# A change to a kernel

A Trainium2 kernel in raw Bass. Each change is traced through the code before it is run; then its result is given, and at the end why.

## The inputs

The reference program's inputs, by name, type and shape:

~~~text
x: float32 [6250, 96]
src: int32 [100000]
dst: int32 [100000]
edge_attr_32: float32 [100000, 32]
edge_weight: float32 [100000]
L0_gnn_mW1: float32 [128, 96]
L0_gnn_mb1: float32 [96]
L0_gnn_mW2: float32 [96, 96]
L0_gnn_mb2: float32 [96]
L0_gnn_gW1: float32 [128, 96]
L0_gnn_gb1: float32 [96]
L0_gnn_gW2: float32 [96, 1]
L0_gnn_gb2: float32 [1]
L0_gnn_uW1: float32 [192, 96]
L0_gnn_ub1: float32 [96]
L0_gnn_uW2: float32 [96, 96]
L0_gnn_ub2: float32 [96]
L0_gnn_ln_g: float32 [96]
L0_gnn_ln_b: float32 [96]
L1_gnn_W: float32 [96, 96]
L1_gnn_b: float32 [96]
~~~

## The kernel

This version passes the check below. Parts that the changes do not touch are left out, as marked.

~~~python
import concourse.bass as bass
from concourse import mybir
from contextlib import ExitStack
P = 128
N, E = 6250, 100000
ND, ED = 96, 32
TG = 8
GE = TG * P
TURNS = -(-E // (2 * GE))
NG = 2 * TURNS
NT = NG * TG
NB = -(-N // P)
NP = NB * P
W = 80
NW = -(-NP // W)
AW = NP + 2 * W
VC = ND + 2
HC = 2 * ND
SLOTS = 8
ROUNDS = NG // SLOTS
LEFT = NG % SLOTS
LAG = 2
LAST = 4
REST = NT - -(-E // P)
SQUASH_AFTER = (0, 3)
WD = 12
HH = -(-NB // 2)
HW = HH * WD
TW = TG * WD
TURN = 5
MIXED = NG // TURN * TURN
DENSE = [g for g in range(MIXED) if g % TURN in (0, 3)]
GATHERED = [g for g in range(NG) if g not in DENSE]
ND2 = len(DENSE) // 2
DT = len(DENSE) * TG
WCH = 26
EPS = 1e-5
ROOT_SEED = float(0x5F3759DF)
def second_pass():
    made, waiting = {}, None
    for g in range(NG):
        if g in DENSE:
            waiting = g
        else:
            made[g] = [g] if waiting is None else [g, waiting]
            waiting = None
    order = [g for at in sorted(made) for g in made[at]]
    place = {g: n for n, g in enumerate(order)}
    added_at = {g: at + 1 for at in made for g in made[at]}
    parts = []
    for b in [0] + list(range(1, NB, 2)):
        n = 1 if b == 0 else 2
        needs = range(min(2 * (b + n - 1) + 3, NG))
        parts.append((b, n, max(added_at[g] for g in needs), max(place[g] for g in needs) + 1))
    return made, place, parts
MADE, PLACE, PARTS = second_pass()
assert ND + ED == P and NB == TURNS and SLOTS % 2 == 0 and LEFT == 2
def gnn_kernel(nc, t, out):
    fp32, i32, bf16 = mybir.dt.float32, mybir.dt.int32, mybir.dt.bfloat16
    ALU = mybir.AluOpType
    ACT = mybir.ActivationFunctionType
    AX = mybir.AxisListType.X
    ds = bass.ds
    x1s_table = nc.dram_tensor("x1s_table", [NP, ND], fp32, kind="Internal").ap()
    ctx = ExitStack()
    with ctx:
        def sb(name, shape, dt=fp32):
            return ctx.enter_context(nc.sbuf_tensor(name, shape, dt))
        def sem(name):
            return ctx.enter_context(nc.semaphore(name))
        ident = sb("ident", [P, P])
        before = sb("before", [P, NG])
# ... lines 73 to 106 left out
        steer = sb("steer", [1, 3 * NG + 1], i32)
        dst_i = sb("dst_i", [P, NT], i32)
        dst_rel = sb("dst_rel", [P, NT])
        weight = sb("weight", [P, NT])
# ... lines 111 to 116 left out
        acc1 = sb("acc1", [VC, AW])
        idx = sb("idx", [P, NT], i32)
        rows = [sb(f"rows{v}", [P, TG, ND]) for v in range(SLOTS)]
# ... lines 120 to 124 left out
        hot_place = edges_1[:, 0:TG * 2 * HW].rearrange("p (k c) -> p k c", k=2 * TG)
        hot_low = edges_1[:, TG * 2 * HW:TG * (2 * HW + P)].rearrange("p (k c) -> p k c", k=TG)
        hot = [sb(f"hot{u}", [P, TG, W]) for u in range(2)]
# ... lines 128 to 130 left out
        lo8 = sb("lo8", [NG, TG])
# ... lines 132 to 135 left out
        is_dense = sb("is_dense", [NG, 1])
        spread8 = sb("spread8", [NG, DT])
        node8 = sb("node8", [NG, TG, WD])
        node_of = sb("node_of", [TW, NG])
        src_low = sb("src_low", [P, DT])
        cell = sb("cell", [P, DT, 2])
        sum_rows = [sb(f"sum_rows{u}", [TW, ND]) for u in range(2)]
        hot_node = [sb(f"hot_node{u}", [TW, W]) for u in range(2)]
        far_rel = sb("far_rel", [P, TG])
        far_hot = sb("far_hot", [P, TG, W])
        agg_t = sb("agg_t", [ND, 2 * P])
        upd_t = sb("upd_t", [ND + 1, 2 * P])
        wsum = sb("wsum", [P, 2 * P])
        h = sb("h", [P, LAST, ND])
# ... lines 150 to 160 left out
        def psum(name):
            return ctx.enter_context(nc.psum_tensor(name, [P, 512], fp32))
        def psum_pair(name):
            return ctx.enter_context(nc.psum_tensor(name, [P, 2, 512], fp32))
# ... lines 165 to 167 left out
        ps_win = psum("ps_win")
        ps_fix = psum("ps_fix")
        ps_bt = psum("ps_bt")
        ps_bn = psum("ps_bn")
        places_ps = ps_fix[:, 0:HW]
# ... lines 173 to 212 left out
        s_xstc = sem("s_xstc")
        s_xsw = sem("s_xsw")
        s_rows2 = [sem(f"s_rows2{v}") for v in range(SLOTS)]
        s_hot2 = sem("s_hot2")
        s_win2 = [sem(f"s_win2{u}") for u in range(2)]
        s_acc2 = sem("s_acc2")
        s_hot_d = sem("s_hot_d")
        s_hot_n = sem("s_hot_n")
        s_cells = sem("s_cells")
        s_cellc = sem("s_cellc")
        s_rowsum = sem("s_rowsum")
        s_rowsumc = sem("s_rowsumc")
        s_far_hot2 = sem("s_far_hot2")
# ... lines 226 to 230 left out
        s_out = sem("s_out")
        def at(eng, place):
            return place if isinstance(place, int) else eng.snap(place)
        def wait(eng, s, count):
            if not isinstance(count, int) or count > 0:
                eng.wait_ge(s, count)
        def run_pass(eng, step_fn, block_a=None, block_b=None, even=None, odd=None, ahead=False, end=None, close=None, finish=None, usual=None):
            def second_part(b):
                if block_b is not None:
                    block_b(b)
            def beside(g):
                lag = even if g % 2 == 0 else odd
                return None if lag is None or g // 2 < lag else g // 2 - lag
            if ahead:
                step_fn(0, 0, True, None)
                eng.wait_ge(s_steer, 1)
            first = 1 if ahead else 0
            hard = eng.value_load(steer[0:1, 3 * NG:3 * NG + 1], min_val=0, max_val=NG * NW)
            with eng.If(hard < 1):
                if usual is not None:
                    usual()
                else:
                    for g in range(first, NG):
                        step_fn(g // SLOTS, g % SLOTS, True, beside(g))
                if end is not None:
                    end()
            with eng.Else():
                for v in range(first, SLOTS):
                    step_fn(0, v, False, None)
                with eng.Fori(1, ROUNDS) as k:
                    for v in range(SLOTS):
                        step_fn(k, v, False, None)
                for v in range(LEFT):
                    step_fn(ROUNDS, v, False, None)
                if close is not None:
                    close()
                if block_a is not None:
                    block_a(0)
                    with eng.Fori(1, NB) as b:
                        block_a(b)
                        second_part(b - 1)
                    second_part(NB - 1)
                if finish is not None:
                    finish()
        def group_rows(k, v):
            last = isinstance(k, int) and SLOTS * k + v == NG - 1
            return 16 * (TG * (k + 1) - (REST if last else 0))
        def spaced(items):
            return items + [None] * (TG // 2 - len(items))
# ... lines 280 to 282 left out
        def flat(ap):
            return ap.rearrange("p a b -> p (a b)")
        WTS = [(w1[:, 0:ND], t["mW1"]), (w1[:, ND:HC], t["gW1"]),
# ... lines 286 to 298 left out
        def _(sp):
            sp.dma_start(idx[:, 0:IDX_FIRST], t["src_t"][:, 0:IDX_FIRST]).then_inc(s_idx[0], 16)
            sp.dma_start(dst_rows[:, :], t["dst_rows"]).then_inc(s_win_in, 16)
            sp.dma_start(feat[0][ND:P, :], edge_view[:, 0, :]).then_inc(s_edge[0], 16)
            for dst, src in WTS[:N_W1]:
                sp.dma_start(dst, src).then_inc(s_w1, 16)
            sp.dma_start(idx[:, IDX_FIRST:NT], t["src_t"][:, IDX_FIRST:NT]).then_inc(s_idx[1], 16)
            sp.dma_start(dst_i[:, :], t["dst_t"]).then_inc(s_dst, 16)
            sp.dma_start(weight[:, :], t["weight_t"]).then_inc(s_dst, 16)
            for dst, src in WTS[N_W1:]:
                sp.dma_start(dst, src).then_inc(s_wts, 16)
            sp.dma_start(feat[1][ND:P, :], edge_view[:, 1, :]).then_inc(s_edge[1], 16)
            sp.dma_start(x_t[:, :], t["x_t"]).then_inc(s_nodes, 16)
            sp.dma_start(x_nat[:, :, :], t["x_nat"].rearrange("(b p) c -> p b c", p=P)).then_inc(s_nodes, 16)
            def end1():
                for m in range(1, LAST, 2):
                    sp.wait_ge(s_xs, NB - LAST + m + 1)
                    sp.dma_start(x1s_view[:, NB - LAST + m, :], x_nat[:, NB - LAST + m, :]).then_inc(s_xsw, 16)
                for first, n, _, _ in PARTS:
                    for m in range(n):
                        sp.wait_ge(s_y, first + m + 1)
                        sp.dma_start(out_view[:, first + m, :], y[:, m, :]).then_inc(s_out, 16)
            sp.wait_ge(s_steer, 1)
            hard = sp.value_load(steer[0:1, 3 * NG:3 * NG + 1], min_val=0, max_val=NG * NW)
            with sp.If(hard < 1):
                end1()
        @block.gpsimd
        def _(pool):
            def gathers(g, slot, table, rows_sem):
                last = g == NG - 1
                for k in range(TG - (REST if last else 0)):
                    nc.gpsimd.indirect_dma_start(
                        out=rows[slot][:, k, :], out_offset=None, in_=table,
                        in_offset=bass.IndirectOffsetOnAxis(ap=idx[:, TG * g + k:TG * g + k + 1], axis=0)).then_inc(
                            rows_sem[slot], 16)
            def const(ins):
                ins.then_inc(s_const, 1)
                return 1
            n_const = 0
            pool.wait_ge(s_idx[0], 16)
            gathers(0, 0, t["x_nat"], s_rows)
            n_const += const(nc.gpsimd.memset(ident[:, :], 0.0))
            n_const += const(nc.gpsimd.memset(ones[:, :], 1.0))
            n_const += const(nc.gpsimd.memset(ones_b[:, :], 1.0))
            n_const += const(nc.gpsimd.iota(iota_i[:, :], [[1, HW]], base=0, channel_multiplier=0))
            n_const += const(nc.gpsimd.iota(win_i[:, :], [[W, NW]], base=0, channel_multiplier=0))
            n_const += const(nc.gpsimd.iota(due_i[:, :], [[0, 1]], base=-P // 2, channel_multiplier=P // 2))
            pool.wait_ge(s_const, n_const)
            n_const += const(nc.gpsimd.affine_select(out=ident[:, :], in_=ident[:, :], compare_op=ALU.not_equal, fill=1.0,
                                                     base=0, pattern=[[-1, P]], channel_multiplier=1))
            n_const += const(nc.gpsimd.affine_select(out=before[:, :], in_=ones[:, 0:NG], compare_op=ALU.is_gt, fill=0.0,
                                                     base=0, pattern=[[1, NG]], channel_multiplier=-1))
            n_const += const(nc.gpsimd.affine_select(out=pick_w[:, :], in_=ones[:, 0:1], compare_op=ALU.is_gt, fill=0.0,
                                                     base=-ND, pattern=[[0, 1]], channel_multiplier=1))
            assert n_const == N_CONST
            for g in range(1, NG):
                if TG * g == IDX_FIRST:
                    pool.wait_ge(s_idx[1], 16)
                if g >= SLOTS:
                    pool.wait_ge(s_xt, 2 * (g - SLOTS) + 2)
                gathers(g, g % SLOTS, t["x_nat"], s_rows)
            pool.wait_ge(s_steer, 1)
            hard = pool.value_load(steer[0:1, 3 * NG:3 * NG + 1], min_val=0, max_val=NG * NW)
            pool.wait_ge(s_xt, 2 * NG)
            with pool.If(hard < 1):
                pool.wait_ge(s_xsw, 16 * NB)
                for i, g in enumerate(GATHERED):
                    if i >= SLOTS:
                        pool.wait_ge(s_acc2, PLACE[GATHERED[i - SLOTS]] + 1)
                    gathers(g, i % SLOTS, x1s_table, s_rows2)
            with pool.Else():
                pool.wait_ge(s_xsw, 16 * NB)
                for g in range(NG):
                    if g >= SLOTS:
                        pool.wait_ge(s_acc2, g - SLOTS + 1)
                    gathers(g, g % SLOTS, x1s_table, s_rows2)
        @block.tensor
        def _(pe):
# ... lines 377 to 399 left out
            def window1(g, u, easy):
                pe.wait_ge(s_vals, g + 1)
                window(g, u, easy, vals[u], VC, s_acc, s_win, s_far_hot, s_far_win)
            def transposes(k, v):
                g = SLOTS * k + v
                pe.wait_ge(s_rows[v], group_rows(k, v))
                for m in range(TG):
                    if m % 4 == 0:
                        wait(pe, s_feat, 2 * g - 1 + m // 4)
                    mm = nc.tensor.transpose(ps_xt[m // 4][0:ND, P * (m % 4):P * (m % 4 + 1)], rows[v][:, m, :], ident[:, :])
                    if m % 4 == 3:
                        mm.then_inc(s_xt, 1)
# ... lines 412 to 442 left out
            def place(b):
                if isinstance(b, int) and b > NB - LAST:
                    return b - (NB - LAST), NB - LAST
                return 0, b
            def agg(b, n, added, copied):
                pe.wait_ge(s_acc, added)
                if isinstance(b, int) and b == 0:
                    pe.wait_ge(s_wts, WTS_LANDED)
                    pe.wait_ge(s_nodes, 32)
                    pe.wait_ge(s_fill, 1)
                wait(pe, s_xstc, copied)
                nc.tensor.matmul(ps_bt[0:ND, 0:P * n], mw2[:, :], acc1[0:ND + 1, ds(P * b, P * n)],
                                 start=True, stop=True).then_inc(s_agg, n)
            def upd_in(b, n, slot, read):
                pe.wait_ge(s_aggc, b + n)
                nc.tensor.matmul(ps_bt[0:ND, P * n:2 * P * n], uw1x[:, :], x_t[:, ds(P * b, P * n)], start=True, stop=False)
                nc.tensor.matmul(ps_bt[0:ND, P * n:2 * P * n], uw1a[:, :], agg_t[:, 0:P * n],
                                 start=False, stop=True).then_inc(s_upre, n)
                wait(pe, s_updr, read)
                pe.wait_ge(s_wsum, b + n)
                for m in range(n):
                    nc.tensor.matmul(ps_bn[:, VC * (slot + m) + ND:VC * (slot + m) + ND + 1], wsum[ND:VC, P * m:P * (m + 1)],
                                     pick_w[ND:VC, :], start=True, stop=True)
            def upd_out(b, n, slot):
                pe.wait_ge(s_ugelu, b + n)
                for m in range(n):
                    nc.tensor.matmul(ps_bn[:, VC * (slot + m):VC * (slot + m) + ND], upd_t[:, P * m:P * (m + 1)], uw2[:, :],
                                     start=True, stop=True).then_inc(s_upd, 1)
            def block1a(b):
                agg(b, 1, NG, b - 1)
                upd_in(b, 1, 0, b)
                upd_out(b, 1, 0)
            def close1():
                window1(NG - 2, 0, False)
                window1(NG - 1, 1, False)
            def end1():
                window1(NG - 2, 0, True)
                window1(NG - 1, 1, True)
                agg(NB - 2, 2, NG, NB - LAST - 1)
                upd_in(NB - 2, 2, *place(NB - 2))
                upd_out(NB - 2, 2, place(NB - 2)[0])
                block1b(NB - LAST - 1)
                pe.wait_ge(s_xstc, NB - LAST)
                pe.wait_ge(s_xs, NB)
                for m in range(LAST):
                    nc.tensor.transpose(ps_bt[0:ND, P * m:P * (m + 1)], x_nat[:, NB - LAST + m, :], ident[:, :]).then_inc(s_xst, 1)
            def block1b(b, easy=True):
                wait(pe, s_xstc, b)
                pe.wait_ge(s_xs, b + 1)
                nc.tensor.transpose(ps_bt[0:ND, 2 * P:3 * P], x_nat[:, b, :] if easy else xs[:, :], ident[:, :]).then_inc(s_xst, 1)
            run_pass(pe, step1, block1a, lambda b: block1b(b, False), ahead=True, even=LAG + 3, odd=LAG, end=end1, close=close1)
            def step2(k, v, easy, b):
                g, u = SLOTS * k + v, v % 2
                pe.wait_ge(s_rows2[v], group_rows(k, v))
                pe.wait_ge(s_hot2, g + 1)
                window(g, u, easy, rows[v], ND, s_acc2, s_win2[u], s_far_hot2, s_far_win2)
            def block2(b, n=1):
                pe.wait_ge(s_sum2, b + n)
                wait(pe, s_finr, b)
                for m in range(n):
                    nc.tensor.matmul(ps_bn[:, VC * m:VC * m + ND], agg_t[:, P * m:P * (m + 1)], w_gcn[:, :],
                                     start=True, stop=True).then_inc(s_fin, 1)
            def dense2(d):
                for k in range(TG):
                    if k % (TG // 2) == 0:
                        pe.wait_ge(s_hot_d, 2 * d + 2 * k // TG + 1)
                    wait(pe, s_cellc, TG * d + k - 1)
                    for m in range(2):
                        mm = nc.tensor.matmul(ps_pair[k % 2][:, m, 0:HW], hot_low[:, k, :], hot_place[:, 2 * k + m, :],
                                              start=True, stop=True)
                    mm.then_inc(s_cells, 1)
                if d == 0:
                    pe.wait_ge(s_xs, NB)
                    pe.wait_ge(s_xstc, NB)
                wait(pe, s_rowsumc, d)
                pe.wait_ge(s_cellc, TG * (d + 1))
                for c in range(NB):
                    mm = nc.tensor.matmul(ps_bt[0:TW, 0:ND], wide[:, TW * c:TW * (c + 1)],
                                          x_nat[:, c, :], start=(c == 0), stop=(c == NB - 1))
                mm.then_inc(s_rowsum, 1)
            def place_sums(d, n):
                pe.wait_ge(s_rowsumc, d + 1)
                pe.wait_ge(s_hot_n, d + 1)
                wait(pe, s_acc2, n)
                nc.tensor.matmul(ps_win[0:ND, 0:W], sum_rows[d % 2][:, :], hot_node[d % 2][:, :],
                                 start=True, stop=True).then_inc(s_win2[n % 2], 1)
            def gathered_sums(i, n):
                pe.wait_ge(s_rows2[i % SLOTS], group_rows(i // SLOTS, i % SLOTS) - (16 * REST if i == len(GATHERED) - 1 else 0))
                pe.wait_ge(s_hot2, i + 1)
                wait(pe, s_acc2, n)
                for k in range(TG):
                    mm = nc.tensor.matmul(ps_win[0:ND, 0:W], rows[i % SLOTS][:, k, :], hot[i % 2][:, k, :],
                                          start=(k == 0), stop=(k == TG - 1))
                mm.then_inc(s_win2[n % 2], 1)
            def usual2():
                for at in range(NG + 3):
                    if at in DENSE:
                        dense2(DENSE.index(at))
                    for g in MADE.get(at, []):
                        if g in DENSE:
                            place_sums(DENSE.index(g), PLACE[g])
                        else:
                            gathered_sums(GATHERED.index(g), PLACE[g])
                    for b, n, ready, _ in PARTS:
                        if at == ready + 1:
                            block2(b, n)
            run_pass(pe, step2, block2, usual=usual2)
        @block.scalar
        def _(act):
            def copy_rows(g, u):
                for m in range(2):
                    act.wait_ge(s_xt, 2 * g + m + 1)
                    nc.scalar.activation(feat[u][0:ND, 4 * P * m:4 * P * (m + 1)], ps_xt[m][0:ND, :], ACT.Copy).then_inc(s_feat, 1)
            def step1(k, v, easy, b):
                g, u = SLOTS * k + v, v % 2
                if isinstance(g, int) and g == 0:
                    copy_rows(0, 0)
                if not (isinstance(g, int) and g >= NG - 2):
                    copy_rows(g + 1, 1 - u)
                wait(act, s_vals, g - 1)
                beside = ([] if b is None else [None, lambda: block1b(b)] if u == 0 else
                          [lambda: copy_sums(b, 1), None, lambda: upd_gelu(b, 1)])
                for j, also in enumerate(spaced(beside)):
                    act.wait_ge(s_pre, 4 * g + j + 1)
                    nc.scalar.activation(flat(hid[u][:, 2 * j:2 * j + 2, :]), ps_hid[j % 2][:, 0:2 * HC], ACT.Gelu).then_inc(s_gelu, 1)
                    if j == (0 if isinstance(g, int) and g == NG - 1 else SQUASH_AFTER[u]) and not (isinstance(g, int) and g == 0):
# ... lines 569 to 573 left out
                if not (isinstance(g, int) and g >= NG - 2):
                    act.dma_start(feat[u][ND:P, :], edge_view[:, ds(g + 2, 1), :].rearrange("p o c -> p (o c)")).then_inc(s_edge[u], 16)
            def squash1(g, u):
                act.wait_ge(s_logit, g + 1)
                nc.scalar.activation(squash[u][:, :], logit[u][:, :], ACT.Tanh, bias=half_gb2[:, :], scale=0.5).then_inc(s_squash, 1)
            def copy_sums(b, n):
                wait(act, s_upd, b)
                act.wait_ge(s_agg, b + n)
                nc.scalar.activation(agg_t[:, 0:P * n], ps_bt[0:ND, 0:P * n], ACT.Copy).then_inc(s_aggc, n)
                nc.scalar.activation(wsum[ND:VC, 0:P * n], acc1[ND:VC, ds(P * b, P * n)], ACT.Copy).then_inc(s_wsum, n)
            def upd_gelu(b, n):
                act.wait_ge(s_upre, b + n)
                nc.scalar.activation(upd_t[0:ND, 0:P * n], ps_bt[0:ND, P * n:2 * P * n], ACT.Gelu).then_inc(s_ugelu, n)
            def block1a(b):
                copy_sums(b, 1)
                upd_gelu(b, 1)
            def close1():
                squash1(NG - 1, 1)
            def end1():
                squash1(NG - 1, 1)
                copy_sums(NB - 2, 2)
                upd_gelu(NB - 2, 2)
                block1b(NB - LAST - 1)
                for m in range(0, LAST, 2):
                    act.wait_ge(s_xs, NB - LAST + m + 1)
                    act.dma_start(x1s_view[:, NB - LAST + m, :], x_nat[:, NB - LAST + m, :]).then_inc(s_xsw, 16)
                act.wait_ge(s_xst, NB)
                nc.scalar.activation(acc1[0:ND, P * (NB - LAST):P * NB], ps_bt[0:ND, 0:P * LAST], ACT.Copy).then_inc(s_xstc, LAST)
            def block1b(b, easy=True):
                b = at(act, b)
                act.wait_ge(s_xs, b + 1)
                act.dma_start(x1s_view[:, ds(b, 1), :], x_nat[:, ds(b, 1), :] if easy else xs[:, :].rearrange("p (o c) -> p o c", o=1)).then_inc(s_xsw, 16)
                act.wait_ge(s_xst, b + 1)
                nc.scalar.activation(acc1[0:ND, ds(P * b, P)], ps_bt[0:ND, 2 * P:3 * P], ACT.Copy).then_inc(s_xstc, 1)
            run_pass(act, step1, block1a, lambda b: block1b(b, False), ahead=True, even=LAG + 3, odd=LAG, end=end1, close=close1)
            def step2(k, v, easy, b):
                pass
            def block2(b, added, n=1):
                act.wait_ge(s_acc2, added)
                wait(act, s_fin, b)
                nc.scalar.activation(agg_t[:, 0:P * n], acc1[0:ND, ds(P * b, P * n)], ACT.Copy).then_inc(s_sum2, n)
            def block2b(b):
                b = at(act, b)
                act.wait_ge(s_y, b + 1)
                act.dma_start(out_view[:, ds(b, 1), :], y[:, 0:1, :]).then_inc(s_out, 16)
            def dense2(d):
                wait(act, s_rowsum, d)
                for k in range(TG):
                    act.wait_ge(s_cells, TG * d + k + 1)
                    nc.scalar.activation(dense_b[:, :, :, k, :], ps_pair[k % 2][:, :, 0:HW].rearrange("p h (c j) -> p h c j", j=WD), ACT.Copy).then_inc(s_cellc, 1)
                act.wait_ge(s_rowsum, d + 1)
                nc.scalar.activation(sum_rows[d % 2][:, :], ps_bt[0:TW, 0:ND], ACT.Copy).then_inc(s_rowsumc, 1)
            def usual2():
                for at in range(NG + 3):
                    if at in DENSE:
                        dense2(DENSE.index(at))
                    for b, n, ready, added in PARTS:
                        if at == ready:
                            block2(b, added, n)
            run_pass(act, step2, lambda b: block2(b, NG), block2b, usual=usual2)
            act.wait_ge(s_out, 16 * NB)
        @block.vector
        def _(dve):
            nc.vector.memset(b1_split[:, :, :], 0.0)
            nc.vector.memset(rin[:, :], 1.0)
            nc.vector.memset(chosen[:, :], 0.0)
            nc.vector.memset(upd_t[ND:ND + 1, :], 1.0).then_inc(s_fill, 1)
            chain = [0]
            def link(ins):
                chain[0] += 1
                ins.then_inc(s_chain, 1)
                dve.wait_ge(s_chain, chain[0])
            by_turn = lambda a: a[:, 0:MIXED].rearrange("p (x r) -> p x r", r=TURN)[:, :, 0:4:3]
            nc.vector.drain()
            link(nc.vector.memset(by_turn(chosen), 1.0))
            dve.wait_ge(s_win_in, 16)
            tiles = dst_rows[:, :].rearrange("g (k e) -> g k e", k=TG)
            nc.vector.tensor_reduce(lo8[:, :], tiles, AX, ALU.min)
            link(nc.vector.tensor_reduce(hi8[:, :], tiles, AX, ALU.max))
# ... lines 653 to 668 left out
            link(nc.vector.scalar_tensor_tensor(spread[:, 3 * NG:3 * NG + 1], lo[:, :], due[0:NG, :], extra[:, :],
                                                ALU.is_lt, ALU.add))
            nc.vector.scalar_tensor_tensor(spread[:, 3 * NG:3 * NG + 1], over[:, :], is_dense[:, :], spread[:, 3 * NG:3 * NG + 1],
                                           ALU.mult, ALU.add)
            nc.vector.tensor_scalar(spread[:, 2 * NG:3 * NG], before[0:NG, :], extra[:, :], None, ALU.mult).then_inc(s_spread, 1)
            own = lambda a: a[:, 0:MIXED].rearrange("p (x r) -> p x r", r=TURN)
            for m in range(2):
                nc.vector.tensor_tensor(spread8[:, :].rearrange("p (x s k) -> p x s k", s=2, k=TG)[:, :, m, :],
                                        own(ident[0:NG, 0:NG])[:, :, 3 * m:3 * m + 1].to_broadcast([NG, ND2, TG]),
                                        lo8[:, :].rearrange("p (o k) -> p o k", o=1).to_broadcast([NG, ND2, TG]), ALU.mult)
            nc.vector.scalar_tensor_tensor(node8[:, :, :], lo8[:, :].rearrange("p (k o) -> p k o", o=1).to_broadcast([NG, TG, WD]),
                                           lo[:, :], places_ps[0:NG, 0:WD].rearrange("p (o w) -> p o w", o=1).to_broadcast([NG, TG, WD]),
                                           ALU.subtract, ALU.add).then_inc(s_spread8, 1)
            dve.wait_ge(s_bcast, 1)
            nc.vector.tensor_copy(steer[0:1, :], ps_bn[0:1, 0:3 * NG + 1])
            link(nc.vector.tensor_copy(lo_all[:, :], ps_bn[:, 0:NG]))
# ... lines 685 to 707 left out
            def column(ap):
                return ap.rearrange("p (k o) -> p k o", o=1)
            dve.wait_ge(s_idx[0], 16)
            dve.wait_ge(s_idx[1], 16)
            dve.wait_ge(s_bcast8, 1)
            turns = lambda a: a[:, 0:TG * MIXED].rearrange("p (x r k) -> p x r k", r=TURN, k=TG)
            pairs = lambda a: a.rearrange("p (x s k) -> p x s k", s=2, k=TG)
            rel8 = flat(h[:, :, :])[:, 0:DT]
            high8 = flat(h_g[:, :, :])[:, 0:DT].bitcast(i32)
            low8 = flat(h2[:, :, :])[:, 0:DT].bitcast(i32)
            nc.vector.tensor_copy(node_of[:, :], ps_bt[0:TW, DT:DT + NG])
            for m in range(2):
                nc.vector.tensor_tensor(pairs(rel8)[:, :, m, :], turns(dst_i)[:, :, 3 * m, :], pairs(ps_bt[:, 0:DT])[:, :, m, :],
                                        ALU.subtract)
                nc.vector.tensor_scalar(pairs(high8)[:, :, m, :], turns(idx)[:, :, 3 * m, :], 7, None, ALU.logical_shift_right)
                nc.vector.tensor_scalar(pairs(low8)[:, :, m, :], turns(idx)[:, :, 3 * m, :], P - 1, None, ALU.bitwise_and)
            nc.vector.drain()
            nc.vector.tensor_copy(src_low[:, :], low8)
            nc.vector.scalar_tensor_tensor(cell[:, :, 0:1], column(high8), float(WD), column(rel8), ALU.mult, ALU.add)
            nc.vector.drain()
            nc.vector.tensor_scalar(cell[:, :, 1:2], cell[:, :, 0:1], float(-HW), None, ALU.add).then_inc(s_bcast8, 1)
            def over_window(ap):
                return ap.rearrange("p (k o) -> p k o", o=1).to_broadcast([P, TG, W])
            def one_hot(place, rel):
                return nc.vector.tensor_tensor(
                    place[:, :, :], over_window(rel),
                    places_ps[:, 0:W].rearrange("p (o w) -> p o w", o=1).to_broadcast([P, TG, W]), ALU.is_equal)
            def weigh_hot(place, g, easy):
                if easy:
                    by = weight_ps[:, TG * (g % WCH):TG * (g % WCH + 1)]
                else:
                    by = weight[:, ds(TG * g, TG)]
                return nc.vector.tensor_tensor(place[:, :, :], place[:, :, :], over_window(by), ALU.mult)
            def take_window(acc, rws, g, u, easy, win_sem, win_count, acc_sem, far_hot_sem, far_win_sem, weigh):
                first_node = dve.value_load(steer[0:1, ds(g, 1)], min_val=0, max_val=NP - 1)
                nc.vector.drain()
                dve.wait_ge(win_sem, win_count)
                added = nc.vector.tensor_tensor(acc[0:rws, ds(first_node, W)], acc[0:rws, ds(first_node, W)],
                                                ps_win[0:rws, 0:W], ALU.add)
                if easy:
                    added.then_inc(acc_sem, 1)
                    return
                more = dve.value_load(steer[0:1, ds(NG + g, 1)], min_val=0, max_val=NW - 1)
                with dve.If(more > 0):
                    done = dve.value_load(steer[0:1, ds(2 * NG + g, 1)], min_val=0, max_val=NW * NG)
                    with dve.Fori(1, more + 1) as w:
                        nc.vector.drain()
                        nc.vector.tensor_scalar(far_rel[:, :], dst_rel[:, ds(TG * g, TG)], win_off[:, ds(w, 1)], None,
                                                ALU.subtract)
                        nc.vector.drain()
                        if weigh:
                            one_hot(far_hot, far_rel[:, :])
                            nc.vector.drain()
                            weigh_hot(far_hot, g, False).then_inc(far_hot_sem, 1)
                        else:
                            one_hot(far_hot, far_rel[:, :]).then_inc(far_hot_sem, 1)
                        dve.wait_ge(far_win_sem, done + w)
                        node = nc.s_assert_within(dve.snap(first_node + w * W), 0, AW - W)
                        nc.vector.tensor_tensor(acc[0:rws, ds(node, W)], acc[0:rws, ds(node, W)],
                                                ps_win[0:rws, 0:W], ALU.add)
                nc.vector.drain()
                nc.vector.memset(far_rel[:, 0:1], 0.0).then_inc(acc_sem, 1)
# ... lines 770 to 783 left out
            def window1(g, u, easy):
                take_window(acc1, VC, g, u, easy, s_win, g + 1, s_acc, s_far_hot, s_far_win, False)
            def gate1(g, u):
                dve.wait_ge(s_squash, g + 1)
                nc.vector.tensor_scalar(gate_ps[u], squash[u][:, :], 0.5, 0.5, ALU.mult, ALU.add)
                nc.vector.drain()
                nc.vector.tensor_copy(vals[u][:, :, ND:ND + 1], column(gate_ps[u]))
                nc.vector.tensor_tensor(vals[u][:, :, 0:ND], hid[u][:, :, 0:ND],
                                        column(gate_ps[u]).to_broadcast([P, TG, ND]), ALU.mult).then_inc(s_vals, 1)
# ... lines 793 to 810 left out
            def close1(easy=False):
                gate1(NG - 1, 1)
                window1(NG - 2, 0, easy)
                window1(NG - 1, 1, easy)
            def block1(firsts, seconds, easy=True):
# ... lines 816 to 846 left out
                for m, b in enumerate(seconds):
                    root_b = root[:, n_a + m:n_a + m + 1]
                    if not easy:
                        wait(dve, s_xst, b)
                        wait(dve, s_xsw, 16 * b)
                    nc.vector.tensor_scalar(row(x_nat, b) if easy else xs[:, :], h2_c[:, m, :], root_b, dinv[:, ds(b, 1)], ALU.mult,
                                            ALU.mult).then_inc(s_xs, 1)
                for m, b in enumerate(seconds):
                    root_b = root[:, n_a + m:n_a + m + 1]
# ... lines 856 to 858 left out
                for m, b in enumerate(firsts):
                    nc.vector.scalar_tensor_tensor(h2[:, m, :], h_g[:, m, :], root[:, m:m + 1], row(x1b, b), ALU.mult, ALU.add)
            def block1a(b, easy=True):
                block1([b], [] if isinstance(b, int) and b == 0 else [b - 1], easy)
            def finish1():
                block1([], [NB - 1], False)
            def end1():
                close1(True)
                last = list(range(NB - LAST, NB))
                block1(last, [NB - LAST - 1])
                block1([], last)
            run_pass(dve, step1, lambda b: block1a(b, False), ahead=True, even=LAG + 1, end=end1, close=close1, finish=finish1)
            dve.wait_ge(s_xstc, NB)
            def step2(k, v, easy, b):
                g, u = SLOTS * k + v, v % 2
                one_hot(hot[u], dst_rel[:, ds(TG * g, TG)])
                nc.vector.drain()
                weigh_hot(hot[u], g, False).then_inc(s_hot2, 1)
                if not (isinstance(g, int) and g == 0):
                    take_window(acc1, ND, g - 1, 1 - u, easy, s_win2[1 - u], SLOTS // 2 * k + v // 2 + u, s_acc2, s_far_hot2, s_far_win2, True)
            def close2(easy=False):
                take_window(acc1, ND, NG - 1, 1, easy, s_win2[1], TURNS, s_acc2, s_far_hot2, s_far_win2, True)
            def dense2(d):
                g = DENSE[d]
                nc.vector.tensor_scalar(hot_node[d % 2][:, :], places_ps[0:TW, 0:W], node_of[:, g:g + 1], None,
                                        ALU.is_equal).then_inc(s_hot_n, 1)
                for m in range(2):
                    ks = range(TG // 2 * m, TG // 2 * (m + 1))
                    wait(dve, s_cells, TG * (d - 1) + ks[-1] + 1)
                    for k in ks:
                        nc.vector.tensor_scalar(hot_low[:, k, :], places_ps[:, 0:P], src_low[:, TG * d + k:TG * d + k + 1],
                                                weight[:, TG * g + k:TG * g + k + 1], ALU.is_equal, ALU.mult)
                    cells = cell[:, TG * d + ks[0]:TG * d + ks[-1] + 1, :].rearrange("p k (h o) -> p (k h) o", o=1)
                    nc.vector.tensor_tensor(hot_place[:, 2 * ks[0]:2 * ks[-1] + 2, :], cells.to_broadcast([P, TG, HW]),
                                            places_ps.rearrange("p (o w) -> p o w", o=1).to_broadcast([P, TG, HW]),
                                            ALU.is_equal).then_inc(s_hot_d, 1)
            def gathered2(i, g):
                if i == 0 or g // WCH != GATHERED[i - 1] // WCH:
                    nc.vector.drain()
                    these = weight[:, TG * WCH * (g // WCH):min(NT, TG * WCH * (g // WCH + 1))]
                    nc.vector.tensor_copy(weight_ps[:, 0:these.shape[1]], these)
                one_hot(hot[i % 2], dst_rel[:, TG * g:TG * (g + 1)])
                nc.vector.drain()
                weigh_hot(hot[i % 2], g, True).then_inc(s_hot2, 1)
            def usual2():
                for at in range(NG + 3):
                    if at in DENSE:
                        dense2(DENSE.index(at))
                    elif at < NG:
                        gathered2(GATHERED.index(at), at)
                    for g in MADE.get(at - 1, []):
                        n = PLACE[g]
                        take_window(acc1, ND, g, 0, True, s_win2[n % 2], n // 2 + 1, s_acc2, None, None, True)
                    for b, n, ready, _ in PARTS:
                        if at == ready + 2:
                            block2(list(range(b, b + n)))
            def block2(blocks):
                n = len(blocks)
                nc.vector.drain()
                for m, b in enumerate(blocks):
                    if m == 0:
                        dve.wait_ge(s_fin, blocks[-1] + 1)
                    nc.vector.scalar_tensor_tensor(h[:, m, :], ps_bn[:, VC * m:VC * m + ND], dinv[:, ds(b, 1)],
                                                   x1b[:, ds(b, 1), :].rearrange("p o c -> p (o c)"),
                                                   ALU.mult, ALU.add).then_inc(s_finr, 1)
                nc.vector.drain()
                for m in range(n):
                    nc.vector.bn_stats(stats[:, m, :], h[:, m, :])
                nc.vector.drain()
                for m in range(n):
                    nc.vector.bn_aggr(mv[:, m, :], stats[:, m, :])
                nc.vector.drain()
                nc.vector.tensor_scalar(rin[:, 0:n].rearrange("p (k o) -> p k o", o=1), mv[:, 0:n, 1:2], EPS, None, ALU.add)
                rsqrt(n)
                wait(dve, s_out, 16 * blocks[0])
                for m in range(n):
                    nc.vector.tensor_scalar(y[:, m, :], h[:, m, :], mv[:, m, 0:1], root[:, m:m + 1], ALU.subtract,
                                            ALU.mult).then_inc(s_y, 1)
            run_pass(dve, step2, lambda b: block2([b]), close=close2, usual=usual2)
N_CONST = 9
IDX_FIRST = 2 * TG
def kernel(**inputs):
# ... lines 941 to 945 left out
    EPAD = NT * P
    def by_tile(v, fill):
        full = np.full((EPAD,), fill, v.dtype)
        full[:E] = v
        return full.reshape(NT, P).T
# ... lines 951 to 973 left out
    t = {k[3:]: nc.dram_tensor(k, v.shape, mb.dt.from_np(v.dtype), kind="ExternalInput").ap() for k, v in arrays.items()}
    out = nc.dram_tensor("out_nodes", (NP, ND), mb.dt.float32, kind="ExternalOutput").ap()
# ... lines 976 to 979 left out
~~~

## The check

Each version is built for the chip and then run in the instruction-level simulator with its race detector on. The run must end, and the outputs must be finite and agree with the reference within bounds. A version can fail by a data race, a semaphore race, a deadlock, NaN or inf, wrong values, a read of memory that it has not written, or a refusal by the build. The simulator fills memory that was never written with NaN and refuses most reads of bytes that still belong to an earlier tile.

## Change 1, to the kernel above

~~~diff
--- before.py
+++ after.py
@@ -27,33 +27,27 @@
 HH = -(-NB // 2)
 HW = HH * WD
 TW = TG * WD
-TURN = 5
-MIXED = NG // TURN * TURN
-DENSE = [g for g in range(MIXED) if g % TURN in (0, 3)]
+TURN = 3
+NTURN = NG // TURN
+MIXED = NTURN * TURN
+DENSE = list(range(0, MIXED, TURN))
 GATHERED = [g for g in range(NG) if g not in DENSE]
-ND2 = len(DENSE) // 2
-DT = len(DENSE) * TG
+DT = NTURN * TG
 WCH = 26
 EPS = 1e-5
 ROOT_SEED = float(0x5F3759DF)
 def second_pass():
-    made, waiting = {}, None
-    for g in range(NG):
-        if g in DENSE:
-            waiting = g
-        else:
-            made[g] = [g] if waiting is None else [g, waiting]
-            waiting = None
-    order = [g for at in sorted(made) for g in made[at]]
+    turns = [[TURN * q + 1, TURN * q + 2, TURN * q] for q in range(NTURN)] + [list(range(MIXED, NG))]
+    order = [g for turn in turns for g in turn]
     place = {g: n for n, g in enumerate(order)}
-    added_at = {g: at + 1 for at in made for g in made[at]}
+    added = {g: q for q, turn in enumerate(turns) for g in turn}
     parts = []
     for b in [0] + list(range(1, NB, 2)):
         n = 1 if b == 0 else 2
         needs = range(min(2 * (b + n - 1) + 3, NG))
-        parts.append((b, n, max(added_at[g] for g in needs), max(place[g] for g in needs) + 1))
-    return made, place, parts
-MADE, PLACE, PARTS = second_pass()
+        parts.append((b, n, max(added[g] for g in needs), max(place[g] for g in needs) + 1))
+    return turns, place, parts
+TURNS2, PLACE, PARTS = second_pass()
 assert ND + ED == P and NB == TURNS and SLOTS % 2 == 0 and LEFT == 2
 def gnn_kernel(nc, t, out):
     fp32, i32, bf16 = mybir.dt.float32, mybir.dt.int32, mybir.dt.bfloat16
@@ -139,8 +133,8 @@
         node_of = sb("node_of", [TW, NG])
         src_low = sb("src_low", [P, DT])
         cell = sb("cell", [P, DT, 2])
-        sum_rows = [sb(f"sum_rows{u}", [TW, ND]) for u in range(2)]
-        hot_node = [sb(f"hot_node{u}", [TW, W]) for u in range(2)]
+        sum_rows = sb("sum_rows", [TW, ND])
+        hot_node = sb("hot_node", [TW, W])
         far_rel = sb("far_rel", [P, TG])
         far_hot = sb("far_hot", [P, TG, W])
         agg_t = sb("agg_t", [ND, 2 * P])
@@ -216,6 +210,7 @@
         s_hot2 = sem("s_hot2")
         s_win2 = [sem(f"s_win2{u}") for u in range(2)]
         s_acc2 = sem("s_acc2")
+        s_win3 = sem("s_win3")
         s_hot_d = sem("s_hot_d")
         s_hot_n = sem("s_hot_n")
         s_cells = sem("s_cells")
@@ -520,32 +515,35 @@
                     mm = nc.tensor.matmul(ps_bt[0:TW, 0:ND], wide[:, TW * c:TW * (c + 1)],
                                           x_nat[:, c, :], start=(c == 0), stop=(c == NB - 1))
                 mm.then_inc(s_rowsum, 1)
-            def place_sums(d, n):
+            def place_sums(d, n, col):
                 pe.wait_ge(s_rowsumc, d + 1)
                 pe.wait_ge(s_hot_n, d + 1)
-                wait(pe, s_acc2, n)
-                nc.tensor.matmul(ps_win[0:ND, 0:W], sum_rows[d % 2][:, :], hot_node[d % 2][:, :],
-                                 start=True, stop=True).then_inc(s_win2[n % 2], 1)
-            def gathered_sums(i, n):
+                nc.tensor.matmul(ps_win[0:ND, W * col:W * (col + 1)], sum_rows[:, :], hot_node[:, :],
+                                 start=True, stop=True).then_inc(s_win3, 1)
+            def gathered_sums(i, n, col):
                 pe.wait_ge(s_rows2[i % SLOTS], group_rows(i // SLOTS, i % SLOTS) - (16 * REST if i == len(GATHERED) - 1 else 0))
                 pe.wait_ge(s_hot2, i + 1)
-                wait(pe, s_acc2, n)
+                if col == 0:
+                    wait(pe, s_acc2, n)
                 for k in range(TG):
-                    mm = nc.tensor.matmul(ps_win[0:ND, 0:W], rows[i % SLOTS][:, k, :], hot[i % 2][:, k, :],
+                    mm = nc.tensor.matmul(ps_win[0:ND, W * col:W * (col + 1)], rows[i % SLOTS][:, k, :], hot[i % 2][:, k, :],
                                           start=(k == 0), stop=(k == TG - 1))
-                mm.then_inc(s_win2[n % 2], 1)
+                mm.then_inc(s_win3, 1)
             def usual2():
-                for at in range(NG + 3):
-                    if at in DENSE:
-                        dense2(DENSE.index(at))
-                    for g in MADE.get(at, []):
+                for q, turn in enumerate(TURNS2):
+                    if q < NTURN:
+                        dense2(q)
+                    for b, n, ready, _ in PARTS:
+                        if ready == q - 1:
+                            block2(b, n)
+                    for col, g in enumerate(turn):
                         if g in DENSE:
-                            place_sums(DENSE.index(g), PLACE[g])
+                            place_sums(q, PLACE[g], col)
                         else:
-                            gathered_sums(GATHERED.index(g), PLACE[g])
-                    for b, n, ready, _ in PARTS:
-                        if at == ready + 1:
-                            block2(b, n)
+                            gathered_sums(GATHERED.index(g), PLACE[g], col)
+                for b, n, ready, _ in PARTS:
+                    if ready == NTURN:
+                        block2(b, n)
             run_pass(pe, step2, block2, usual=usual2)
         @block.scalar
         def _(act):
@@ -622,14 +620,18 @@
                     act.wait_ge(s_cells, TG * d + k + 1)
                     nc.scalar.activation(dense_b[:, :, :, k, :], ps_pair[k % 2][:, :, 0:HW].rearrange("p h (c j) -> p h c j", j=WD), ACT.Copy).then_inc(s_cellc, 1)
                 act.wait_ge(s_rowsum, d + 1)
-                nc.scalar.activation(sum_rows[d % 2][:, :], ps_bt[0:TW, 0:ND], ACT.Copy).then_inc(s_rowsumc, 1)
+                wait(act, s_win3, TURN * d)
+                nc.scalar.activation(sum_rows[:, :], ps_bt[0:TW, 0:ND], ACT.Copy).then_inc(s_rowsumc, 1)
             def usual2():
-                for at in range(NG + 3):
-                    if at in DENSE:
-                        dense2(DENSE.index(at))
+                for q in range(NTURN + 1):
                     for b, n, ready, added in PARTS:
-                        if at == ready:
+                        if ready == q - 1:
                             block2(b, added, n)
+                    if q < NTURN:
+                        dense2(q)
+                for b, n, ready, added in PARTS:
+                    if ready == NTURN:
+                        block2(b, added, n)
             run_pass(act, step2, lambda b: block2(b, NG), block2b, usual=usual2)
             act.wait_ge(s_out, 16 * NB)
         @block.vector
@@ -643,7 +645,7 @@
                 chain[0] += 1
                 ins.then_inc(s_chain, 1)
                 dve.wait_ge(s_chain, chain[0])
-            by_turn = lambda a: a[:, 0:MIXED].rearrange("p (x r) -> p x r", r=TURN)[:, :, 0:4:3]
+            by_turn = lambda a: a[:, 0:MIXED].rearrange("p (x r) -> p x r", r=TURN)[:, :, 0:1]
             nc.vector.drain()
             link(nc.vector.memset(by_turn(chosen), 1.0))
             dve.wait_ge(s_win_in, 16)
@@ -672,10 +674,9 @@
                                            ALU.mult, ALU.add)
             nc.vector.tensor_scalar(spread[:, 2 * NG:3 * NG], before[0:NG, :], extra[:, :], None, ALU.mult).then_inc(s_spread, 1)
             own = lambda a: a[:, 0:MIXED].rearrange("p (x r) -> p x r", r=TURN)
-            for m in range(2):
-                nc.vector.tensor_tensor(spread8[:, :].rearrange("p (x s k) -> p x s k", s=2, k=TG)[:, :, m, :],
-                                        own(ident[0:NG, 0:NG])[:, :, 3 * m:3 * m + 1].to_broadcast([NG, ND2, TG]),
-                                        lo8[:, :].rearrange("p (o k) -> p o k", o=1).to_broadcast([NG, ND2, TG]), ALU.mult)
+            nc.vector.tensor_tensor(spread8[:, :].rearrange("p (x k) -> p x k", k=TG),
+                                    own(ident[0:NG, 0:NG])[:, :, 0:1].to_broadcast([NG, NTURN, TG]),
+                                    lo8[:, :].rearrange("p (o k) -> p o k", o=1).to_broadcast([NG, NTURN, TG]), ALU.mult)
             nc.vector.scalar_tensor_tensor(node8[:, :, :], lo8[:, :].rearrange("p (k o) -> p k o", o=1).to_broadcast([NG, TG, WD]),
                                            lo[:, :], places_ps[0:NG, 0:WD].rearrange("p (o w) -> p o w", o=1).to_broadcast([NG, TG, WD]),
                                            ALU.subtract, ALU.add).then_inc(s_spread8, 1)
@@ -711,16 +712,14 @@
             dve.wait_ge(s_idx[1], 16)
             dve.wait_ge(s_bcast8, 1)
             turns = lambda a: a[:, 0:TG * MIXED].rearrange("p (x r k) -> p x r k", r=TURN, k=TG)
-            pairs = lambda a: a.rearrange("p (x s k) -> p x s k", s=2, k=TG)
+            by_tile = lambda a: a.rearrange("p (x k) -> p x k", k=TG)
             rel8 = flat(h[:, :, :])[:, 0:DT]
             high8 = flat(h_g[:, :, :])[:, 0:DT].bitcast(i32)
             low8 = flat(h2[:, :, :])[:, 0:DT].bitcast(i32)
             nc.vector.tensor_copy(node_of[:, :], ps_bt[0:TW, DT:DT + NG])
-            for m in range(2):
-                nc.vector.tensor_tensor(pairs(rel8)[:, :, m, :], turns(dst_i)[:, :, 3 * m, :], pairs(ps_bt[:, 0:DT])[:, :, m, :],
-                                        ALU.subtract)
-                nc.vector.tensor_scalar(pairs(high8)[:, :, m, :], turns(idx)[:, :, 3 * m, :], 7, None, ALU.logical_shift_right)
-                nc.vector.tensor_scalar(pairs(low8)[:, :, m, :], turns(idx)[:, :, 3 * m, :], P - 1, None, ALU.bitwise_and)
+            nc.vector.tensor_tensor(by_tile(rel8), turns(dst_i)[:, :, 0, :], by_tile(ps_bt[:, 0:DT]), ALU.subtract)
+            nc.vector.tensor_scalar(by_tile(high8), turns(idx)[:, :, 0, :], 7, None, ALU.logical_shift_right)
+            nc.vector.tensor_scalar(by_tile(low8), turns(idx)[:, :, 0, :], P - 1, None, ALU.bitwise_and)
             nc.vector.drain()
             nc.vector.tensor_copy(src_low[:, :], low8)
             nc.vector.scalar_tensor_tensor(cell[:, :, 0:1], column(high8), float(WD), column(rel8), ALU.mult, ALU.add)
@@ -878,20 +877,20 @@
                     take_window(acc1, ND, g - 1, 1 - u, easy, s_win2[1 - u], SLOTS // 2 * k + v // 2 + u, s_acc2, s_far_hot2, s_far_win2, True)
             def close2(easy=False):
                 take_window(acc1, ND, NG - 1, 1, easy, s_win2[1], TURNS, s_acc2, s_far_hot2, s_far_win2, True)
-            def dense2(d):
+            def dense2(d, m):
                 g = DENSE[d]
-                nc.vector.tensor_scalar(hot_node[d % 2][:, :], places_ps[0:TW, 0:W], node_of[:, g:g + 1], None,
+                ks = range(TG // 2 * m, TG // 2 * (m + 1))
+                wait(dve, s_cells, TG * (d - 1) + ks[-1] + 1)
+                for k in ks:
+                    nc.vector.tensor_scalar(hot_low[:, k, :], places_ps[:, 0:P], src_low[:, TG * d + k:TG * d + k + 1],
+                                            weight[:, TG * g + k:TG * g + k + 1], ALU.is_equal, ALU.mult)
+                cells = cell[:, TG * d + ks[0]:TG * d + ks[-1] + 1, :].rearrange("p k (h o) -> p (k h) o", o=1)
+                nc.vector.tensor_tensor(hot_place[:, 2 * ks[0]:2 * ks[-1] + 2, :], cells.to_broadcast([P, TG, HW]),
+                                        places_ps.rearrange("p (o w) -> p o w", o=1).to_broadcast([P, TG, HW]),
+                                        ALU.is_equal).then_inc(s_hot_d, 1)
+            def node2(d):
+                nc.vector.tensor_scalar(hot_node[:, :], places_ps[0:TW, 0:W], node_of[:, DENSE[d]:DENSE[d] + 1], None,
                                         ALU.is_equal).then_inc(s_hot_n, 1)
-                for m in range(2):
-                    ks = range(TG // 2 * m, TG // 2 * (m + 1))
-                    wait(dve, s_cells, TG * (d - 1) + ks[-1] + 1)
-                    for k in ks:
-                        nc.vector.tensor_scalar(hot_low[:, k, :], places_ps[:, 0:P], src_low[:, TG * d + k:TG * d + k + 1],
-                                                weight[:, TG * g + k:TG * g + k + 1], ALU.is_equal, ALU.mult)
-                    cells = cell[:, TG * d + ks[0]:TG * d + ks[-1] + 1, :].rearrange("p k (h o) -> p (k h) o", o=1)
-                    nc.vector.tensor_tensor(hot_place[:, 2 * ks[0]:2 * ks[-1] + 2, :], cells.to_broadcast([P, TG, HW]),
-                                            places_ps.rearrange("p (o w) -> p o w", o=1).to_broadcast([P, TG, HW]),
-                                            ALU.is_equal).then_inc(s_hot_d, 1)
             def gathered2(i, g):
                 if i == 0 or g // WCH != GATHERED[i - 1] // WCH:
                     nc.vector.drain()
@@ -900,18 +899,36 @@
                 one_hot(hot[i % 2], dst_rel[:, TG * g:TG * (g + 1)])
                 nc.vector.drain()
                 weigh_hot(hot[i % 2], g, True).then_inc(s_hot2, 1)
+            def first_node(g):
+                return dve.value_load(steer[0:1, g:g + 1], min_val=0, max_val=NP - 1)
             def usual2():
-                for at in range(NG + 3):
-                    if at in DENSE:
-                        dense2(DENSE.index(at))
-                    elif at < NG:
-                        gathered2(GATHERED.index(at), at)
-                    for g in MADE.get(at - 1, []):
-                        n = PLACE[g]
-                        take_window(acc1, ND, g, 0, True, s_win2[n % 2], n // 2 + 1, s_acc2, None, None, True)
+                for m in range(2):
+                    dense2(0, m)
+                for q, turn in enumerate(TURNS2):
+                    if q < NTURN:
+                        node2(q)
+                    for g in turn:
+                        if g not in DENSE:
+                            gathered2(GATHERED.index(g), g)
                     for b, n, ready, _ in PARTS:
-                        if at == ready + 2:
+                        if ready == q - 1:
                             block2(list(range(b, b + n)))
+                    if q + 1 < NTURN:
+                        for m in range(2):
+                            dense2(q + 1, m)
+                    nodes = [first_node(g) for g in turn]
+                    nc.vector.drain()
+                    for col, g in enumerate(turn):
+                        if col:
+                            nc.vector.drain()
+                        else:
+                            dve.wait_ge(s_win3, PLACE[turn[-1]] + 1)
+                        node = nodes[col]
+                        nc.vector.tensor_tensor(acc1[0:ND, ds(node, W)], acc1[0:ND, ds(node, W)], ps_win[0:ND, W * col:W * (col + 1)],
+                                                ALU.add).then_inc(s_acc2, 1)
+                for b, n, ready, _ in PARTS:
+                    if ready == NTURN:
+                        block2(list(range(b, b + n)))
             def block2(blocks):
                 n = len(blocks)
                 nc.vector.drain()
~~~

### Trace

1. Hunks in order.
 - Constants: TURN 3, NTURN 32, MIXED 96, DENSE = 0,3,…,93, DT 256. `ND2` goes, and `second_pass` now returns turns.
 - `sum_rows` and `hot_node` become single buffers.
 - New semaphore `s_win3`.
 - PE: `place_sums` and `gathered_sums` write columns `W * col` of `ps_win`; `usual2` walks turns.
 - ACT: `dense2` gains a wait on `s_win3`, and `usual2` is reordered.
 - DVE setup: `by_turn`, `spread8`, `rel8`, `high8`, `low8` have one slot per turn.
 - DVE pass 2: `dense2(d, m)`, `node2`, `first_node`, and adds three at a time.

2. Numbers. E=100000 gives TURNS=49, NG=98, NT=784, REST=2, NB=49, NP=6272, AW=6432. TURNS2 is [1,2,0], [4,5,3], …, [94,95,93], [96,97]: 33 turns. PLACE is 3q, 3q+1, 3q+2 within turn q, and 96, 97 for the last. GATHERED has 66 members. PLACE covers 0..97 once each.

3. Setup shapes. `own(ident[0:NG, 0:NG])[:, :, 0:1]` is [98,32,1], broadcast to [98,32,8]; `lo8` broadcasts to the same. Element (p,x,k) is ident[p,3x]·lo8[p,k], which picks group 3x, equal to DENSE[x]. `turns(dst_i)[:, :, 0, :]` is [128,32,8] and matches `by_tile(ps_bt[:, 0:DT])`. `node_of` reads `ps_bt[0:TW, DT:DT+NG]`, columns 256..353 of 512. `h` holds 384 columns and 256 are used. The matmuls into `ps_bt` and the computation of `is_dense` are left out, as are any unseen uses of `ND2`; nothing is assumed there. Each new operand keeps its predecessor's memory kind, and `tensor_tensor` takes only one PSUM tensor input.

4. Does packing three sums in one bank lose data? The columns are 0..79, 80..159, 160..239, below 512. Each group opens with start and finishes before the next on PE. The Trainium skill's PSUM page says a start clears bits over the bank and its quadrants but leaves the data. No group is open when the next one starts, so column 0 survives the start at column 80. The existing `block2` with n=2 also uses two starts in `ps_bn`, consistent with that rule.

5. Can PE write `ps_win` while DVE reads the bank? At col 0 PE runs `wait(pe, s_acc2, n)` with n=3q, so every earlier add has completed. Cols 1 and 2 follow on the same queue, and the same PSUM page has matmuls start and complete in program order. DVE reads after `dve.wait_ge(s_win3, PLACE[turn[-1]] + 1)`: 3 for turn 0, 51 for turn 16, 98 for the last. Each equals the total increments through that turn. The two sides alternate strictly, which also rules out a bank collision.

6. Single `hot_node`: `node2(q)` overwrites it after the DVE queue passed the wait `s_win3 >= 3q` of turn q-1, and `place_sums(q-1)` made the last of those increments. The new value is guarded by `pe.wait_ge(s_hot_n, d + 1)`. Single `sum_rows`: ACT waits `s_win3` at 3d, which includes `place_sums(d-1)`, and PE reads after `s_rowsumc >= d+1`. For d=0 no wait is needed.

7. `hot[i % 2]`: turn q writes i=2q and 2q+1, after turn q-1's matmuls on i=2q-2 and 2q-1 were covered by `s_win3`. Turn 32 writes i=64, 65. `rows`: the pool waits `PLACE[GATHERED[i - SLOTS]] + 1`; for i=8 that is 1, and the first add itself implies `s_win3 >= 3`, so slot 0 was read. The last gather, i=65, has slot 1 with 8·8+6=70 DMAs, thus 1120; `group_rows(8,1)`=1152 minus 32 gives 1120.

8. `hot_low` and `hot_place`: `dense2(q+1, m)` waits `s_cells` at 8q+4 or 8q+8, so PE has read those halves. For d=0 the counts are -4 and 0, skipped. PE waits `s_hot_d` at 2d+1 and 2d+2, and the 64 increments serve all 32 d.

9. Is there a cycle? Turn 0: DVE does both halves of dense2(0), node2(0), two hots, then dense2(1,·) needing `s_cells` 4 and 8. PE dense2(0) needs only those halves, ACT's `s_cellc` and, from the first pass, `s_xs` and `s_xstc` at NB. ACT dense2(0) waits nothing from the sums. PE then has rowsumc=1, hot_n=1 and rows, making s_win3=3, and DVE adds. Turn 1: ACT first does block2 of b=0 with `s_acc2 >= 3`, satisfied by turn 0's adds, then dense2(1). PE runs dense2(1), whose halves DVE issued during turn 0, then block2. DVE reaches block2 after its hots and waits for `s_fin >= 1`; PE needs nothing from DVE beyond that point to get there. Middle turn q repeats this: ACT's wait 3q is met by turn q-1. The chain always points backwards.

10. The parts. b=0 is ready at turn 0 with added 3; b=1 needs groups 0..6: turn 2, added 9; b=3 needs 0..10: turn 3, added 12 (group 9 has place 11). Four groups per part and three per turn give at most one part per turn. b=45 needs 0..94: turn 31, done at q=32, which ACT's `range(NTURN + 1)` and both TURNS2 loops reach. b=47 is ready at 32, done by each trailing loop. Order across PE, ACT, DVE and SP agrees with PARTS.

11. ACT reads `acc1` for a part before DVE adds the later windows. `due_i` has base -64 and step 64, and a group with `lo` below due counts as hard. So on this path group g starts at 64(g-1) or above; the first group outside the needs, g=2(b+n)+1, starts at 128(b+n), just past the part. Every needed group is counted in `added`.

12. The adds themselves: windows overlap between groups, so read-after-write on DVE matters. The Vector engine page warns that its automatic pipeline flush does not make this safe. The code issues `nc.vector.drain()` before col 0 and between columns, an explicit instruction; the previous turn's last add is also behind the next turn's drain. Bounds: node up to 6271 plus 80 is 6351, inside 6432. Three loaded registers are live together; exhaustion of registers cannot be judged from the printed lines, though three is modest.

13. `weight_ps`: reload occurs when `g // WCH` changes, with a drain ahead and another before `weigh_hot`. For i=0 it loads chunk 0. At g=26→28 (27 is dense) the chunk changes 1 ahead of use. Closed.

14. If the newly chosen dense groups made `hard` positive, the Else path still uses `s_win2`, intact. Weighing up: no fault found. The riskiest access is the DVE read of three packed sums in `ps_win`, closed by the `s_win3` wait one way and the `s_acc2` wait at col 0 the other. Residual doubt lies in omitted lines and registers. The forecast is a pass.

Verdict before the run: it passes the check (chance of passing: 85 in 100).

### Result

The version passed the check.

## Why change 1 passed

A near version failed with a data race:

~~~text
PsumBankConflict: PSUM bank conflict (core 0): DVE READ(ps_win) and the earlier PE WRITE(ps_win) both use PSUM bank 4, partitions 0-31, and nothing orders them: the earlier instruction is PE instruction #3120 and engine DVE is only synchronized with PE instructions through #3111.
Prior Instruction I-13218 :  PE Matmult wait:S[s_hot_n]>=1 out=[dt.float32@ps_win_set+160:[[512, 96], [1, 80]]] in=[dt.float32@hot_node_set:[[80, 96], [1, 80]], dt.float32@sum_rows_set:[[96, 96], [1, 96]]] start_tensor_calc=True stop_tensor_calc=True tile_size=(128, 128) tile_position=(0, 0)  update:S[s_win3]++1
[cut]
~~~

From that version to this one:

~~~diff
--- before.py
+++ after.py
@@ -922,5 +922,6 @@
                         if col:
                             nc.vector.drain()
-                        dve.wait_ge(s_win3, PLACE[g] + 1)
+                        else:
+                            dve.wait_ge(s_win3, PLACE[turn[-1]] + 1)
                         node = nodes[col]
                         nc.vector.tensor_tensor(acc1[0:ND, ds(node, W)], acc1[0:ND, ds(node, W)], ps_win[0:ND, W * col:W * (col + 1)],
~~~

Three window sums now share one PSUM bank: PE writes `ps_win[0:ND, W * col:W * (col + 1)]` and waits on `s_acc2` only under `if col == 0:`. Columns 1 and 2 follow with no wait on DVE's reads, so DVE must not touch the bank until all three are written. `dve.wait_ge(s_win3, PLACE[turn[-1]] + 1)` ensures that: it asks for 3 in turn 0 and 98 in the last. The next turn's column 0 then waits for 3q adds, so the engines alternate.

The near version waited for `PLACE[g] + 1` per column, only 1 before the first add. Its message names PE #3120, the write at `ps_win_set+160`, column 2 of turn 0 (`s_hot_n` >= 1), while DVE was synchronized through #3111. Eight matmuls of column 1 and one `place_sums` matmul fit the nine instructions after #3111, so the DVE read is likely the column 0 add.

The columns are disjoint, yet the message reports a conflict on bank 4, partitions 0-31. The deciding rule is in the message and in the Trainium skill's PSUM page: two engines must be ordered by bank and quadrant, not by address. That page reports the chip raising `PSUM_COLLISION` for such overlaps; neither version has a chip run.

The trace in hindsight. The forecast was right. Step 5 decided it, with thresholds 3, 51 and 98 and the column 0 wait on `s_acc2`; it also named the bank collision that the near version met. Step 13 is false where it says "At g=26→28 (27 is dense) the chunk changes": 25 // 26 is 0 and 26 // 26 is 1, so the change falls at 25→26, while 26 and 28 are both in chunk 1. The drain before the reload and the one before `weigh_hot` still order it. Step 12's doubt about three live registers is settled for the build by the pass. Step 3 left the `ps_bt` matmuls and `is_dense` open, as unprinted; the pass shows only that they do not fail this check.

To carry over. When several results are packed into one PSUM bank and only the first write waits for the reader, check that the reader's first wait covers the last write of the pack; disjoint columns do not separate two engines in one bank and quadrant.
